# A change to a kernel

A Trainium2 kernel in Tile for eight cores. Each change is traced through the code before it is run; then its result is given, and at the end why.

## The inputs

From the reference program:

~~~python
kernel_name = 'mk_adj_resnorm_d4_adj_r2_e7fe7d'
~~~

The reference program's inputs, by name, type and shape, before any split over the cores:

~~~text
x: bfloat16 [2048, 256]
adj: bfloat16 [2048, 2048]
L0_gnn_W_sa: bfloat16 [256, 256]
L0_gnn_a_sa: bfloat16 [1, 512]
L0_gnn_W_gcnb: bfloat16 [256, 256]
L0_gnn_b_gcnb: bfloat16 [256]
L0_gnn_Wa: bfloat16 [1, 512]
L0_gnn_ba: bfloat16 [1]
L0_gnn_Wb: bfloat16 [1, 512]
L0_gnn_bb: bfloat16 [1]
L1_gnn_W: bfloat16 [8, 256, 32]
L1_gnn_b: bfloat16 [8, 32]
L2_gnn_W: bfloat16 [256, 256]
L2_gnn_b: bfloat16 [256]
L3_gnn_W: bfloat16 [256, 256]
L3_gnn_b: bfloat16 [256]
~~~

## The kernel

This version passes the check below. Parts that the changes do not touch are left out, as marked.

~~~python
from concourse import bass, mybir
from concourse.masks import make_identity
BF = mybir.dt.bfloat16
F32 = mybir.dt.float32
ALU = mybir.AluOpType
ACT = mybir.ActivationFunctionType
ENG = mybir.EngineType
C8 = ("core_a", "core_b", "hbm")
EPS = 1e-5
CC = 0.01 / 0.99
def input_shard_spec():
    return {"x": (C8, None), "adj": (C8, None)}
def kernel(tc, ins, outs):
    nc = tc.nc
    ins = {k: v[:] for k, v in ins.items()}
    out = outs[0]
    groups = [list(range(8))]
    with tc.sbuf_pool(name="sb", bufs=1) as sb, tc.psum_pool(name="ps", bufs=1) as ps:
        def S(shape, dt, name, **kw):
            return sb.tile(shape, dt, name=name, **kw)
        xg0 = [S([128, 8, 256], BF, f"xg0_{t}") for t in range(2)]
        srg = S([128, 8, 4], F32, "srg")
        hg = [S([128, 8, 256], BF, f"hg{t}") for t in range(2)]
        xg = [[S([128, 8, 256], BF, f"xg_{l}_{t}") for t in range(2)] for l in range(4)]
        sg = [[S([128, 8, 1], F32, f"sg_{l}_{t}") for t in range(2)] for l in range(3)]
        shared = [a[:] for p in sg for a in p] + [a[:] for a in xg0] + [a[:] for a in hg] + [srg[:]] + [a[:] for p in xg for a in p]
        ones = S([128, 128], BF, "ones")
        nc.vector.memset(ones[:], 1.0)
        nc.scalar.preload_act_table_set("exp_and_others")
        epst = S([128, 1], F32, "epst")
        nc.vector.memset(epst[:], EPS)
        eps4 = S([128, 1], F32, "eps4")
        nc.vector.memset(eps4[:], 4 * EPS)
        four = S([128, 1], BF, "four")
        nc.vector.memset(four[:], 4.0)
        mhalf = S([128, 1], F32, "mhalf")
        nc.vector.memset(mhalf[:], -0.5)
        x_own = S([128, 2, 256], BF, "x_own")
        nc.sync.dma_start(out=x_own[:], in_=ins["x"].rearrange("(t p) d -> p t d", p=128))
        wsa = S([128, 2, 256], BF, "wsa")
        nc.sync.dma_start(out=wsa[:], in_=ins["L0_gnn_W_sa"].rearrange("(h p) e -> p h e", p=128))
        a_row = S([1, 512], BF, "a_row")
        nc.scalar.dma_start(out=a_row[:], in_=ins["L0_gnn_a_sa"])
        wrow = S([8, 128], BF, "wrow")
        adjn = [S([128, 2, 512], BF, f"adjn{g}") for g in range(4)]
        adj_v = ins["adj"].rearrange("(t p) m -> p t m", p=128)
        def adj_ld(eng, g):
            eng.dma_start(out=adjn[g][:], in_=adj_v[:, :, g * 512 : (g + 1) * 512])
        adj_ld(nc.sync, 0)
        adj_ld(nc.sync, 1)
        adj_ld(nc.sync, 2)
        bab = S([128, 2], BF, "bab")
        nc.sync.dma_start(out=bab[:, 0:1], in_=ins["L0_gnn_ba"].partition_broadcast(128))
        nc.sync.dma_start(out=bab[:, 1:2], in_=ins["L0_gnn_bb"].partition_broadcast(128))
        nc.sync.dma_start(out=wrow[0:4, :], in_=ins["L0_gnn_Wa"].rearrange("o (k p) -> (o k) p", p=128))
        nc.sync.dma_start(out=wrow[4:8, :], in_=ins["L0_gnn_Wb"].rearrange("o (k p) -> (o k) p", p=128))
        babf = S([128, 2], F32, "babf")
        wg = S([128, 2, 258], BF, "wg")
        bg = S([128, 256], BF, "bg")
        w1 = S([128, 2, 256], BF, "w1")
        w2n = S([128, 2, 256], BF, "w2n")
        w3n = S([128, 2, 256], BF, "w3n")
        b1 = S([128, 256], BF, "b1")
        b2 = S([128, 256], BF, "b2")
        b3 = S([128, 256], BF, "b3")
        ident = S([128, 128], BF, "ident")
        make_identity(nc, ident[:])
        onesd = S([128, 128], BF, "onesd")
        nc.gpsimd.memset(onesd[:], -1.0 / 256)
        EN = {ENG.PE, ENG.DVE, ENG.Activation, ENG.Pool, ENG.SP}
        with tc.collective(replica_groups=groups, shared_outs=shared, sems=19) as cc, tc.manual_schedule(engines=EN):
            sems = list(cc.sems)
            def bcast(i, dst, src, pat):
                inc = cc.remote_dma_broadcast_einops(dst, src, remote_sem=sems[i], repeat=pat)
                cc.wait_inc(sems[i], inc, acquire=[dst])
            dmy = ps.tile([128, 512], F32, name="dmy", tag="dmy", bufs=1)
            def warm(n, dst=dmy):
                for _ in range(n):
                    nc.tensor.matmul(dst[:], lhsT=ones[:, 0:128], rhs=ones[:, 0:1].to_broadcast([128, 512]), start=True, stop=True, skip_group_check=True)
            def PT(shape, dt, name, tag, bufs):
                return ps.tile(shape, dt, name=name, tag=tag, bufs=bufs)
            aT = S([128, 16, 256], BF, "aT")
            tps = []
            def adj_t(g):
                tp = PT([128, 4, 256], BF, "tp", "tp", 2)
                tps.append(tp)
                for j in range(4):
                    for t in range(2):
                        nc.tensor.transpose(tp[:, j, t * 128 : (t + 1) * 128], adjn[g][:, t, j * 128 : (j + 1) * 128], ident[:])
            def adj_c(eng, g):
                (nc.scalar.copy if eng else nc.vector.tensor_copy)(aT[:, g * 4 : g * 4 + 4, :], tps[g][:])
            warm(5)
            a_ps = PT([128, 512], F32, "a_ps", "y", 2)
            nc.tensor.matmul(a_ps[:], lhsT=ones[0:1, 0:128], rhs=a_row[:], start=True, stop=True)
            xT_ps = PT([128, 2, 256], BF, "xT_ps", "acc1", 1)
            for t in range(2):
                for h in range(2):
                    nc.tensor.transpose(xT_ps[:, h, t * 128 : (t + 1) * 128], x_own[:, t, h * 128 : (h + 1) * 128], ident[:])
            xT = S([128, 2, 256], BF, "xT")
            nc.scalar.copy(xT[:], xT_ps[:])
            bcast(1, xg0[0][:], x_own[:, 0, :], "R p d -> S p R d")
            vf = S([128, 2, 2], F32, "vf")
            junk = S([128, 256], F32, "junk")
            vc = S([128, 2, 1], BF, "vc")
            vl = S([128, 2, 128], BF, "vl")
            def vec(s):
                for h in range(2):
                    nc.vector.scalar_tensor_tensor(
                        out=junk[:], in0=wsa[:, h, :], scalar=1.0, in1=a_ps[:, (1 - s) * 256 : (2 - s) * 256],
                        op0=ALU.mult, op1=ALU.mult, accum_out=vf[:, h, s : s + 1],
                    )
            vec(0)
            nc.vector.tensor_copy(vc[:], vf[:, :, 0:1])
            warm(1)
            adj_t(0)
            sr_ps = PT([128, 2], F32, "sr_ps", "y", 2)
            k = 0
            for t in range(2):
                for h in range(2):
                    nc.tensor.matmul(sr_ps[:, t : t + 1], lhsT=xT[:, h, t * 128 : (t + 1) * 128], rhs=vc[:, h, :], start=(k == 0), stop=(k == 3), skip_group_check=True)
                    k += 1
            sr = S([128, 2, 2], F32, "sr")
            nc.scalar.activation(sr[:, 1, :], sr_ps[:], ACT.Exp, scale=-0.01)
            nc.scalar.activation(sr[:, 0, :], sr_ps[:], ACT.Copy, scale=-1.0)
            adj_ld(nc.scalar, 3)
            bcast(0, srg[:], sr[:].rearrange("p a t -> p (a t)"), "R p f -> S p R f")
            bcast(2, xg0[1][:], x_own[:, 1, :], "R p d -> S p R d")
            nc.gpsimd.memset(wg[0:1, 0, 0:1], 0.0)
            nc.sync.dma_start(out=wg[:, :, 0:256], in_=ins["L0_gnn_W_gcnb"].rearrange("(h p) e -> p h e", p=128))
            nc.sync.dma_start(out=bg[:], in_=ins["L0_gnn_b_gcnb"].partition_broadcast(128))
            for h in range(2):
                nc.sync.dma_start(out=w1[:, h].rearrange("p (h e) -> p h e", h=8), in_=ins["L1_gnn_W"].rearrange("h (k p) e -> k p h e", p=128)[h])
            nc.sync.dma_start(out=b1[:], in_=ins["L1_gnn_b"].rearrange("h e -> (h e)").partition_broadcast(128))
            for h in range(2):
                nc.sync.dma_start(out=w2n[:, h], in_=ins["L2_gnn_W"].rearrange("(h p) e -> p h e", p=128)[:, h])
            for h in range(2):
                nc.sync.dma_start(out=w3n[:, h], in_=ins["L3_gnn_W"].rearrange("(h p) e -> p h e", p=128)[:, h])
            nc.sync.dma_start(out=b2[:], in_=ins["L2_gnn_b"].partition_broadcast(128))
            nc.sync.dma_start(out=b3[:], in_=ins["L3_gnn_b"].partition_broadcast(128))
            vec(1)
            adj_c(0, 0)
            for h in range(2):
                nc.vector.tensor_scalar(vl[:, h, :], ones[:, 0:128], vf[:, h, 1:2], None, op0=ALU.mult)
            adj_t(1)
            adj_c(1, 1)
            h_ps = PT([128, 2, 256], F32, "h_ps", "dmy", 1)
            for t in range(2):
                for h in range(2):
                    nc.tensor.matmul(h_ps[:, t, :], lhsT=xT[:, h, t * 128 : (t + 1) * 128], rhs=wsa[:, h, :], start=(t == 0 and h == 0), stop=(t == 1 and h == 1), skip_group_check=True)
            h_own = S([128, 2, 256], BF, "h_own")
            for t in range(2):
                (nc.scalar.copy if t else nc.vector.tensor_copy)(h_own[:, t, :], h_ps[:, t, :])
                bcast(17 + t, hg[t][:], h_own[:, t, :], "R p d -> S p R d")
            x2 = S([128, 2, 256], BF, "x2")
            for t in range(2):
                nc.gpsimd.tensor_scalar(x2[:, t, :], x_own[:, t, :], 2.0, None, op0=ALU.mult)
            sl_ps = PT([128, 256], F32, "sl_ps", "sl", 1)
            for h in range(2):
                nc.tensor.matmul(sl_ps[:], lhsT=vl[:, h, :], rhs=xT[:, h, :], start=(h == 0), stop=(h == 1))
            accA = [PT([128, 264], F32, f"accA{t}", f"acc{t}", 1) for t in range(2)]
            lhs0 = lambda kk: xg0[kk // 8][:, kk % 8, :]
            def mm(acc, lhs, rhsT, t, ks, first, last):
                for i, (kk, c) in enumerate(ks):
                    for h in range(2):
                        nc.tensor.matmul(
                            acc[:, h * 128 : (h + 1) * 128], lhsT=lhs(kk)[:, h * 128 : (h + 1) * 128], rhs=rhsT[:, c, t * 128 : (t + 1) * 128],
                            start=(first and i == 0 and h == 0), stop=(last and i == len(ks) - 1 and h == 1), skip_group_check=True,
                        )
            KS = [[(t2 * 8 + r, r * 2 + t2) for r in range(8)] for t2 in range(2)]
            for t in range(2):
                mm(accA[t], lhs0, aT, t, KS[0][:2], True, False)
            for t in range(2):
                mm(accA[t], lhs0, aT, t, KS[0][2:4], False, False)
            adj_t(2)
            for t in range(2):
                mm(accA[t], lhs0, aT, t, KS[1][:4], False, False)
            def degrees(a, b):
                for kk in range(a, b):
                    for t in range(2):
                        nc.tensor.matmul(
                            dg_ps[:, t : t + 1], lhsT=aT[:, kk, t * 128 : (t + 1) * 128], rhs=ones[:, 0:1],
                            start=(t == 0 and kk == 0), stop=(t == 1 and kk == 15), skip_group_check=True,
                        )
            vx = S([128, 2, 3], BF, "vx")
            tab = S([128, 2, 2], F32, "tab")
            epn = S([128, 2], F32, "epn")
            eT = S([128, 16, 256], BF, "eT")
            qm = S([128, 16, 256], BF, "qm")
            ex = S([128, 16, 256], BF, "ex")
            def e_exp(a, b):
                for kk in range(a, b):
                    nc.scalar.activation(ex[:, kk, :], sl_ps[:], ACT.Exp, scale=-0.99, bias=srg[:, kk // 2, kk % 2 : kk % 2 + 1])
            def e_qm(a, b):
                for kk in range(a, b):
                    nc.vector.tensor_scalar(qm[:, kk, :], aT[:, kk, :], 0.0, srg[:, kk // 2, 2 + kk % 2 : 3 + kk % 2], op0=ALU.not_equal, op1=ALU.mult)
            def e_min(g, eng=nc.vector, a=None, b=None):
                a, b = (a, b) if b else (g * 4, g * 4 + 4)
                eng.tensor_tensor(eT[:, a:b, :], ex[:, a:b, :], qm[:, a:b, :], op=ALU.min)
            e_exp(0, 14)
            e_qm(0, 5)
            adj_c(0, 2)
            e_qm(5, 8)
            e_min(0)
            e_qm(8, 10)
            mm(accA[0], lhs0, aT, 0, KS[0][4:6] + KS[1][4:6], False, False)
            adj_t(3)
            wr_ps = PT([128, 8], BF, "wr_ps", "y", 2)
            nc.tensor.transpose(wr_ps[:], wrow[:], ident[0:8, 0:8])
            mm(accA[1], lhs0, aT, 1, KS[0][4:6] + KS[1][4:6], False, False)
            accE = [PT([128, 264], F32, f"accE{t}", "tp", 2) for t in range(2)]
            KN = [(t2 * 8 + r, r * 2 + t2) for r in range(8) for t2 in range(2)]
            def mme(t, ks, first=False):
                for i, (kk, c) in enumerate(ks):
                    nc.tensor.matmul(
                        accE[t][:, 0:256], lhsT=eT[:, c, t * 128 : (t + 1) * 128], rhs=hg[kk // 8][:, kk % 8, :],
                        start=(first and i == 0), stop=False, skip_group_check=True,
                    )
            adj_c(0, 3)
            e_qm(10, 12)
            wrs = S([128, 8], BF, "wrs")
            nc.vector.tensor_copy(wrs[:], wr_ps[:])
            wv = wrs[:].rearrange("p (w k) -> p k w", w=2)
            for h in range(2):
                nc.gpsimd.tensor_copy(vx[:, h, 0:2], wv[:, 2 + h])
                nc.gpsimd.tensor_copy(wg[:, h, 256:258], wv[:, h])
            nc.gpsimd.tensor_copy(vx[:, :, 2:3], vf[:, :, 1:2])
            nc.gpsimd.tensor_copy(babf[:], bab[:])
            e_min(1)
            e_qm(12, 16)
            mme(0, [KN[0], KN[2]], True)
            for t in range(2):
                mm(accA[t], lhs0, aT, t, KS[0][6:] + KS[1][6:], False, True)
            def evac(eng, acc, name):
                s = S([128, 256], BF, name, tag="accs", bufs=4)
                if eng == 0:
                    nc.vector.tensor_copy(s[:], acc[:, 0:256])
                else:
                    nc.scalar.copy(s[:], acc[:, 0:256])
                return s
            sm_ps = PT([128, 2, 3], F32, "sm_ps", "y", 2)
            k = 0
            for t in range(2):
                for h in range(2):
                    nc.tensor.matmul(sm_ps[:, t, :], lhsT=xT[:, h, t * 128 : (t + 1) * 128], rhs=vx[:, h, :], start=(k == 0), stop=(k == 3), skip_group_check=True)
                    k += 1
            sA = [None, None]
            for t in range(2):
                sA[t] = evac(1, accA[t], f"sA{t}")
                e_exp(14 + t, 15 + t)
                if t == 0:
                    nc.scalar.activation(epn[:], sm_ps[:, :, 2], ACT.Exp, scale=0.01)
            nc.vector.tensor_tensor(tab[:], sm_ps[:, :, 0:2], babf[:].unsqueeze(1).to_broadcast([128, 2, 2]), op=ALU.add)
            e_min(2)
            deg = S([128, 2], F32, "deg")
            wmn = S([128, 2], F32, "wmn")
            bst = S([128, 6], F32, "bst")
            bmv = S([128, 2], F32, "bmv")
            epd = S([128, 2], F32, "epd")
            nc.gpsimd.tensor_scalar(epn[:], epn[:], 4 * EPS, None, op0=ALU.mult)
            tb = S([128, 2, 256], BF, "tb")
            att = S([128, 2, 2], F32, "att")
            cst = S([128, 2, 2], F32, "cst")
            rc0 = S([128, 2], F32, "rc0")
            rcb = S([128, 2], F32, "rcb")
            yb = [None, None]
            def post_a(t):
                yb[t] = PT([128, 258], F32, f"yb{t}", "y", 2)
                for h in range(2):
                    nc.tensor.matmul(yb[t][:], lhsT=sA[t][:, h * 128 : (h + 1) * 128], rhs=wg[:, h, :], start=(h == 0), stop=(t == 1 and h == 1), skip_group_check=True)
                if t == 0:
                    nc.tensor.matmul(yb[t][:, 0:256], lhsT=ident[:], rhs=bg[:], start=False, stop=True, skip_group_check=True)
            def gate_in(t):
                nc.vector.tensor_tensor(cst[:, t, :], yb[t][:, 256:258], tab[:, t, :], op=ALU.add)
                nc.scalar.activation(att[:, t, :], cst[:, t, :], ACT.Tanh, scale=0.5)
            def gate_c(t):
                nc.vector.tensor_scalar(cst[:, t, :], att[:, t, :], 1.0, 1e-9, op0=ALU.add, op1=ALU.max)
            def gate(t):
                if t:
                    gate_c(t)
                nc.vector.reciprocal(rc0[:, t : t + 1], cst[:, t, 0:1])
                if t == 0:
                    gate_in(1)
                nc.vector.scalar_tensor_tensor(out=rcb[:, t : t + 1], in0=rc0[:, t : t + 1], scalar=0.25, in1=cst[:, t, 1:2], op0=ALU.mult, op1=ALU.mult)
            dn_ps = [PT([128, 1], F32, f"dn_ps{t}", ("sl", "dmy")[t], 1) for t in range(2)]
            dinv = S([128, 2], F32, "dinv")
            ca = S([128, 2], F32, "ca")
            sc = S([128, 2], F32, "sc")
            ybb = S([128, 256], F32, "ybb")
            def den(t, a, b):
                for kk, c in KN[a:b]:
                    nc.tensor.matmul(dn_ps[t][:], lhsT=eT[:, c, t * 128 : (t + 1) * 128], rhs=four[:], start=(c == 0), stop=(c == 15), skip_group_check=True)
            def gate_den(t):
                if t == 1:
                    nc.vector.tensor_tensor(ybb[:], yb[1][:, 0:256], bg[:], op=ALU.add)
                nc.vector.tensor_scalar(sc[:, t : t + 1], dn_ps[t][:], epn[:, t : t + 1], rcb[:, t : t + 1], op0=ALU.add, op1=ALU.mult)
                tbs(t)
            def gate_inv(t, step):
                if step == 0:
                    nc.vector.tensor_scalar(dinv[:, t : t + 1], dn_ps[t][:], epn[:, t : t + 1], rc0[:, t : t + 1], op0=ALU.add, op1=ALU.mult)
                else:
                    nc.vector.reciprocal(ca[:, t : t + 1], dinv[:, t : t + 1])
            def tbs(t):
                nc.scalar.activation(tb[:, t, :], ybb[:] if t else yb[t][:, 0:256], ACT.Copy, scale=sc[:, t : t + 1])
            wn = [w2n, w3n]
            wnc = [S([128, 2, 256], BF, f"wnc{i}") for i in range(2)]
            wst = S([128, 4, 6], F32, "wst")
            wmv = S([128, 4, 2], F32, "wmv")
            def w_mean(step, i, h):
                j = 2 * i + h
                if step == 0:
                    nc.vector.bn_stats(wst[:, j, :], wn[i][:, h, :])
                elif step == 1:
                    nc.vector.bn_aggr(wmv[:, j, :], wst[:, j, :])
                else:
                    (nc.vector if i else nc.gpsimd).tensor_scalar(wnc[i][:, h, :], wn[i][:, h, :], wmv[:, j, 0:1], None, op0=ALU.subtract)
            mme(0, [KN[1], KN[3], KN[4]])
            post_a(0)
            gate_in(0)
            e_min(3, nc.vector, 12, 14)
            gate_c(0)
            e_min(3, nc.vector, 14, 16)
            mme(0, KN[5:8])
            post_a(1)
            gate(0)
            den(0, 0, 12)
            mme(0, KN[8:11])
            den(0, 12, 16)
            gate_den(0)
            gate_inv(0, 0)
            gate_inv(0, 1)
            gate(1)
            mme(0, KN[11:])
            den(1, 0, 12)
            th = [S([128, 256], BF, f"th{t}") for t in range(2)]
            u0 = [S([128, 256], BF, f"u0_{t}") for t in range(2)]
            def send(l, t, u):
                bcast(3 + 2 * l + t, xg[l][t][:], u[:], "R p d -> S p R d")
            def send_s(l, t, sc):
                bcast(11 + 2 * l + t, sg[l][t][:], sc[:], "R p f -> S p R f")
            w1c = S([128, 2, 256], BF, "w1c")
            wT = [S([128, 2, 256], BF, f"wT{i}") for i in range(2)]
            wp = PT([128, 2, 2, 256], BF, "wp", "sl", 1)
            def w_t(i):
                for oh in range(2):
                    for ih in range(2):
                        nc.tensor.transpose(wp[:, i, ih, oh * 128 : (oh + 1) * 128], wnc[i][:, oh, ih * 128 : (ih + 1) * 128], ident[:])
            degd = S([128, 2], F32, "degd")
            idd = S([128, 2], F32, "idd")
            eid = S([128, 2], F32, "eid")
            sqd = S([128, 2], F32, "sqd")
            def post_e(t):
                nc.tensor.matmul(accE[t][:, 0:256], lhsT=ident[:], rhs=tb[:, t, :], start=False, stop=True, skip_group_check=True)
                nc.scalar.activation(th[t][:], accE[t][:, 0:256], ACT.Tanh, scale=ca[:, t : t + 1])
            def ln0(t):
                nc.vector.tensor_tensor(u0[t][:], th[t][:], x2[:, t, :], op=ALU.add)
                send(0, t, u0[t])
            mv = [[S([128, 2], F32, f"mv{l}_{t}") for t in range(2)] for l in range(4)]
            rs = [[S([128, 1], F32, f"rs{l}_{t}") for t in range(2)] for l in range(4)]
            aS = [S([128, 8, 256], BF, f"aS{t}") for t in range(2)]
            def sc_pool(l, t, r, n):
                hs = slice(n * 128, (n + 1) * 128)
                nc.gpsimd.tensor_scalar(aS[t][:, r, hs], aT[:, 2 * r + t, hs], sg[l - 1][t][:, r, :], None, op0=ALU.mult)
            def sc1(l, t, r):
                if l != 2 and (t, r) == (1, 6):
                    for n in range(2 if l == 3 else 1):
                        sc_pool(l, t, r, n)
                elif r % 4 == 3:
                    nc.scalar.activation(aS[t][:, r, :], aT[:, 2 * r + t, :], ACT.Copy, scale=sg[l - 1][t][:, r, :])
                else:
                    nc.vector.tensor_scalar(aS[t][:, r, :], aT[:, 2 * r + t, :], sg[l - 1][t][:, r, :], None, op0=ALU.mult)
            def scale_a(l, t, ra, rb):
                for r in range(ra, rb):
                    if l == 2 or (t, r) != (0, 6) and (l, t, r) != (3, 0, 3):
                        sc1(l, t, r)
            def stats(l, t, src):
                st = S([128, 6], F32, f"st{l}_{t}")
                if l == 0 and t == 1:
                    for r in range(2):
                        sc1(1, 0, r)
                    for n in range(2):
                        sc_pool(1, 0, 6, n)
                if l == 2 and t == 1:
                    sc1(3, 0, 0)
                    sc1(3, 0, 1)
                nc.vector.bn_stats(st[:], src)
                if (l, t) == (0, 0):
                    gate_inv(1, 0)
                if l == 2 and t == 1:
                    sc1(3, 0, 2)
                if l < 2 and t == 1:
                    sc1(l + 1, 0, 0 if l else 2)
                nc.vector.bn_aggr(mv[l][t][:], st[:])
                if (l, t) == (0, 0):
                    gate_inv(1, 1)
            def rstd0(t):
                if t == 0:
                    vv = S([128, 1], F32, f"vv{t}")
                    nc.vector.tensor_scalar(vv[:], mv[0][t][:, 1:2], 4 * EPS, None, op0=ALU.add)
                    nc.gpsimd.tensor_tensor(rs[0][t][:], vv[:], mhalf[:], op=ALU.pow)
                else:
                    nc.scalar.activation(rs[0][t][:], mv[0][t][:, 1:2], ACT.Abs_reciprocal_sqrt, bias=eps4[:])
                send_s(0, t, rs[0][t])
            mme(1, KN[:1], True)
            post_e(0)
            den(1, 12, 16)
            gate_den(1)
            ln0(0)
            stats(0, 0, u0[0][:])
            rstd0(0)
            mme(1, KN[1:])
            post_e(1)
            w_mean(0, 0, 0)
            w_mean(1, 0, 0)
            w_mean(2, 0, 0)
            w_mean(0, 0, 1)
            w_mean(1, 0, 1)
# ... lines 417 to 420 left out
            w_mean(2, 0, 1)
            dg_ps = PT([128, 2], F32, "dg_ps", "dmy", 1)
            degrees(0, 8)
            w1m = PT([128, 256], F32, "w1m", "tp", 2)
            for h in range(2):
                nc.tensor.matmul(w1m[:], lhsT=onesd[:], rhs=w1[:, h, :], start=(h == 0), stop=(h == 1))
            degrees(8, 16)
            bb = [[b1, b1], [S([128, 256], F32, f"bb2_{t}") for t in range(2)], [S([128, 256], F32, f"bb3_{t}") for t in range(2)]]
            def neg_mean(eng, t):
                eng.tensor_scalar(nmr[t][:], mv[2][t][:, 0:1], rsl[t][:], -1.0, op0=ALU.mult, op1=ALU.mult)
            nmr = [S([128, 1], F32, f"nmr{t}") for t in range(2)]
            def resid(l, t, u, sc, split=False):
                tmp = S([128, 256], F32, f"tmp{l}_{t}")
                if l == 3:
                    nc.scalar.activation(tmp[:], u, ACT.Identity, scale=sc[:], bias=nmr[t][:])
                else:
                    nc.vector.tensor_scalar(tmp[:], u, mv[l - 1][t][:, 0:1], sc[:], op0=ALU.subtract, op1=ALU.mult)
                return tmp if split else resid_b(l, t, tmp)
            def resid2(t, u, sc):
                rr = S([128, 256], BF, f"r2_{t}")
                nc.vector.scalar_tensor_tensor(out=rr[:], in0=u, scalar=sc[:], in1=bb[1][t][:], op0=ALU.mult, op1=ALU.add)
                return rr
            def resid_b(l, t, tmp):
                rr = S([128, 256], BF, f"r{l}_{t}")
                nc.gpsimd.tensor_tensor(rr[:], tmp[:], bb[l - 1][t][:], op=ALU.add)
                return rr
            uu, rsl = u0, rs[0]
            for l in range(1, 4):
                cur = xg[l - 1]
                yprev = y if l > 1 else None
                acc = [PT([128, 264], F32, f"acc{l}_{t}", f"acc{t}", 1) for t in range(2)]
                y = [PT([128, 256], F32, f"yy{l}_{t}", "y", 2) for t in range(2)] if l < 3 else [a[:, 0:256] for a in acc]
                def mml(n, t, rs_, first, last):
                    for i, r in enumerate(rs_):
                        if l == 3:
                            nc.tensor.matmul(
                                y[n], lhsT=aS[t][:, r, n * 128 : (n + 1) * 128], rhs=cur[t][:, r, :],
                                start=(first and i == 0), stop=(last and i == len(rs_) - 1), skip_group_check=True,
                            )
                            continue
                        for h in range(2):
                            nc.tensor.matmul(
                                acc[n][:, h * 128 : (h + 1) * 128], lhsT=cur[t][:, r, h * 128 : (h + 1) * 128], rhs=aS[t][:, r, n * 128 : (n + 1) * 128],
                                start=(first and i == 0 and h == 0), stop=(last and i == len(rs_) - 1 and h == 1), skip_group_check=True,
                            )
                RO = [0, 1, 2, 4, 6, 5, 3, 7] if l == 1 else [0, 1, 2, 4, 5, 6, 3, 7] if l == 2 else [0, 1, 2, 3, 4, 5, 6, 7]
                NB = 7
                rr = [None, None]
                scale_a(l, 0, (3, 1, 3)[l - 1], 8)
                src = [v[:] for v in uu] if l < 3 else [v[:] for v in yprev]
                if l == 1:
                    rr[0] = resid(l, 0, src[0], rsl[0], split=True)
                    nc.vector.tensor_scalar(degd[:], dg_ps[:], 1e-8, None, op0=ALU.add)
                    nc.vector.tensor_copy(deg[:], dg_ps[:])
# ... lines 475 to 509 left out
                def ident_r(t):
                    nc.tensor.matmul(y[t][:], lhsT=ident[:], rhs=rr[t][:], start=(l < 3), stop=False, skip_group_check=True)
# ... lines 512 to 522 left out
                def wmm(t, s):
                    if t == 0 and l == 2:
                        ident_r(t)
                    for h in range(2):
                        rhs = w1c[:, h, :] if l == 1 else wT[l - 2][:, h, :]
                        nc.tensor.matmul(y[t][:], lhsT=s[:, h * 128 : (h + 1) * 128], rhs=rhs, start=False, stop=(h == 1), skip_group_check=True)
                def rT_in(t):
                    for h in range(2):
                        nc.tensor.transpose(rT_ps[t][:, h], (rr if l == 2 else [rr2])[t][:, h * 128 : (h + 1) * 128], ident[:])
                    if t:
                        nc.scalar.copy(rT[t][:], rT_ps[t])
                def v_r(t):
                    for h in range(2):
                        nc.tensor.matmul(vp[t][:], lhsT=rT[t][:, h, :], rhs=wT[1][:, h, :], start=(h == 0), stop=False, skip_group_check=True)
                def v_s(t, s):
                    for h in range(2):
                        nc.tensor.matmul(vp[t][:], lhsT=s[:, h * 128 : (h + 1) * 128], rhs=w23[:, h, :], start=False, stop=(h == 1), skip_group_check=True)
# ... lines 540 to 547 left out
                def ev(t):
                    nc.scalar.copy(un[t][:], y[t][:] if l == 1 else vp[t][:])
                    send(l, t, un[t])
                def rstd(t):
                    nc.scalar.activation(
                        rs[l][t][:], mv[l][t][:, 1:2], ACT.Abs_reciprocal_sqrt,
                        scale=degd[:, t : t + 1] if l == 2 else 1.0, bias=epst[:] if l == 1 else epd[:, t : t + 1],
                    )
                    if l < 3:
                        send_s(l, t, rs[l][t])
                def rstd_q(t):
                    nc.scalar.activation(rq[t][:], mv[2][t][:, 1:2], ACT.Abs_reciprocal_sqrt, scale=idd[:, t : t + 1], bias=eid[:, t : t + 1])
                def fin(t):
                    nc.scalar.activation(un[t][:], y[t][:], ACT.Copy, scale=rs[l][t][:])
                    send(l, t, un[t])
# ... lines 563 to 663 left out
~~~

## The check

Each version is built for the chip and then run in the instruction-level simulator with its race detector on. The run must end, and the outputs must be finite and agree with the reference within bounds. A version can fail by a data race, a semaphore race, a deadlock, NaN or inf, wrong values, a read of memory that it has not written, or a refusal by the build. The simulator fills memory that was never written with NaN and refuses most reads of bytes that still belong to an earlier tile. Tile gives a tile its slot at its first write; tiles of one tag take their slots in the order in which the code first writes them, while other ready work may be reordered; a deadlock over slots is found when the kernel is built.

## Change 1, to the kernel above

~~~diff
--- before.py
+++ after.py
@@ -18,12 +18,12 @@
     with tc.sbuf_pool(name="sb", bufs=1) as sb, tc.psum_pool(name="ps", bufs=1) as ps:
         def S(shape, dt, name, **kw):
             return sb.tile(shape, dt, name=name, **kw)
-        xg0 = [S([128, 8, 256], BF, f"xg0_{t}") for t in range(2)]
+        gg = [S([128, 8, 258], BF, f"gg{t}") for t in range(2)]
         srg = S([128, 8, 4], F32, "srg")
         hg = [S([128, 8, 256], BF, f"hg{t}") for t in range(2)]
         xg = [[S([128, 8, 256], BF, f"xg_{l}_{t}") for t in range(2)] for l in range(4)]
         sg = [[S([128, 8, 1], F32, f"sg_{l}_{t}") for t in range(2)] for l in range(3)]
-        shared = [a[:] for p in sg for a in p] + [a[:] for a in xg0] + [a[:] for a in hg] + [srg[:]] + [a[:] for p in xg for a in p]
+        shared = [a[:] for p in sg for a in p] + [a[:] for a in gg] + [a[:] for a in hg] + [srg[:]] + [a[:] for p in xg for a in p]
         ones = S([128, 128], BF, "ones")
         nc.vector.memset(ones[:], 1.0)
         nc.scalar.preload_act_table_set("exp_and_others")
@@ -41,21 +41,19 @@
         nc.sync.dma_start(out=wsa[:], in_=ins["L0_gnn_W_sa"].rearrange("(h p) e -> p h e", p=128))
         a_row = S([1, 512], BF, "a_row")
         nc.scalar.dma_start(out=a_row[:], in_=ins["L0_gnn_a_sa"])
+        wg = S([128, 2, 258], BF, "wg")
+        nc.scalar.dma_start(out=wg[:, :, 0:256], in_=ins["L0_gnn_W_gcnb"].rearrange("(h p) e -> p h e", p=128))
         wrow = S([8, 128], BF, "wrow")
+        nc.scalar.dma_start(out=wrow[0:4, :], in_=ins["L0_gnn_Wa"].rearrange("o (k p) -> (o k) p", p=128))
+        nc.scalar.dma_start(out=wrow[4:8, :], in_=ins["L0_gnn_Wb"].rearrange("o (k p) -> (o k) p", p=128))
         adjn = [S([128, 2, 512], BF, f"adjn{g}") for g in range(4)]
         adj_v = ins["adj"].rearrange("(t p) m -> p t m", p=128)
-        def adj_ld(eng, g):
-            eng.dma_start(out=adjn[g][:], in_=adj_v[:, :, g * 512 : (g + 1) * 512])
-        adj_ld(nc.sync, 0)
-        adj_ld(nc.sync, 1)
-        adj_ld(nc.sync, 2)
+        for g in range(4):
+            nc.sync.dma_start(out=adjn[g][:], in_=adj_v[:, :, g * 512 : (g + 1) * 512])
         bab = S([128, 2], BF, "bab")
         nc.sync.dma_start(out=bab[:, 0:1], in_=ins["L0_gnn_ba"].partition_broadcast(128))
         nc.sync.dma_start(out=bab[:, 1:2], in_=ins["L0_gnn_bb"].partition_broadcast(128))
-        nc.sync.dma_start(out=wrow[0:4, :], in_=ins["L0_gnn_Wa"].rearrange("o (k p) -> (o k) p", p=128))
-        nc.sync.dma_start(out=wrow[4:8, :], in_=ins["L0_gnn_Wb"].rearrange("o (k p) -> (o k) p", p=128))
         babf = S([128, 2], F32, "babf")
-        wg = S([128, 2, 258], BF, "wg")
         bg = S([128, 256], BF, "bg")
         w1 = S([128, 2, 256], BF, "w1")
         w2n = S([128, 2, 256], BF, "w2n")
@@ -98,11 +96,15 @@
                     nc.tensor.transpose(xT_ps[:, h, t * 128 : (t + 1) * 128], x_own[:, t, h * 128 : (h + 1) * 128], ident[:])
             xT = S([128, 2, 256], BF, "xT")
             nc.scalar.copy(xT[:], xT_ps[:])
-            bcast(1, xg0[0][:], x_own[:, 0, :], "R p d -> S p R d")
+            wr_ps = PT([128, 8], BF, "wr_ps", "acc0", 1)
+            nc.tensor.transpose(wr_ps[:], wrow[:], ident[0:8, 0:8])
             vf = S([128, 2, 2], F32, "vf")
             junk = S([128, 256], F32, "junk")
             vc = S([128, 2, 1], BF, "vc")
             vl = S([128, 2, 128], BF, "vl")
+            vx = S([128, 2, 3], BF, "vx")
+            tab = S([128, 2, 2], F32, "tab")
+            epn = S([128, 2], F32, "epn")
             def vec(s):
                 for h in range(2):
                     nc.vector.scalar_tensor_tensor(
@@ -110,9 +112,11 @@
                         op0=ALU.mult, op1=ALU.mult, accum_out=vf[:, h, s : s + 1],
                     )
             vec(0)
+            wv = wr_ps[:].rearrange("p (w k) -> p k w", w=2)
+            nc.vector.tensor_copy(wg[:, :, 256:258], wv[:, 0:2])
             nc.vector.tensor_copy(vc[:], vf[:, :, 0:1])
+            nc.vector.tensor_copy(vx[:, :, 0:2], wv[:, 2:4])
             warm(1)
-            adj_t(0)
             sr_ps = PT([128, 2], F32, "sr_ps", "y", 2)
             k = 0
             for t in range(2):
@@ -122,11 +126,16 @@
             sr = S([128, 2, 2], F32, "sr")
             nc.scalar.activation(sr[:, 1, :], sr_ps[:], ACT.Exp, scale=-0.01)
             nc.scalar.activation(sr[:, 0, :], sr_ps[:], ACT.Copy, scale=-1.0)
-            adj_ld(nc.scalar, 3)
             bcast(0, srg[:], sr[:].rearrange("p a t -> p (a t)"), "R p f -> S p R f")
-            bcast(2, xg0[1][:], x_own[:, 1, :], "R p d -> S p R d")
-            nc.gpsimd.memset(wg[0:1, 0, 0:1], 0.0)
-            nc.sync.dma_start(out=wg[:, :, 0:256], in_=ins["L0_gnn_W_gcnb"].rearrange("(h p) e -> p h e", p=128))
+            g_ps = [PT([128, 258], F32, f"g_ps{t}", ("acc1", "sl")[t], 1) for t in range(2)]
+            g_own = S([128, 2, 258], BF, "g_own")
+            for t in range(2):
+                for h in range(2):
+                    nc.tensor.matmul(g_ps[t][:], lhsT=xT[:, h, t * 128 : (t + 1) * 128], rhs=wg[:, h, :], start=(h == 0), stop=(h == 1))
+            for t in range(2):
+                nc.scalar.copy(g_own[:, t, :], g_ps[t][:])
+                bcast(1 + t, gg[t][:], g_own[:, t, :], "R p d -> S p R d")
+            nc.gpsimd.memset(bg[0:1, 0:1], 0.0)
             nc.sync.dma_start(out=bg[:], in_=ins["L0_gnn_b_gcnb"].partition_broadcast(128))
             for h in range(2):
                 nc.sync.dma_start(out=w1[:, h].rearrange("p (h e) -> p h e", h=8), in_=ins["L1_gnn_W"].rearrange("h (k p) e -> k p h e", p=128)[h])
@@ -137,10 +146,12 @@
                 nc.sync.dma_start(out=w3n[:, h], in_=ins["L3_gnn_W"].rearrange("(h p) e -> p h e", p=128)[:, h])
             nc.sync.dma_start(out=b2[:], in_=ins["L2_gnn_b"].partition_broadcast(128))
             nc.sync.dma_start(out=b3[:], in_=ins["L3_gnn_b"].partition_broadcast(128))
+            adj_t(0)
             vec(1)
+            for h in range(2):
+                nc.scalar.activation(vl[:, h, :], ones[:, 0:128], ACT.Copy, scale=vf[:, h, 1:2])
+            nc.gpsimd.tensor_copy(vx[:, :, 2:3], vf[:, :, 1:2])
             adj_c(0, 0)
-            for h in range(2):
-                nc.vector.tensor_scalar(vl[:, h, :], ones[:, 0:128], vf[:, h, 1:2], None, op0=ALU.mult)
             adj_t(1)
             adj_c(1, 1)
             h_ps = PT([128, 2, 256], F32, "h_ps", "dmy", 1)
@@ -157,23 +168,26 @@
             sl_ps = PT([128, 256], F32, "sl_ps", "sl", 1)
             for h in range(2):
                 nc.tensor.matmul(sl_ps[:], lhsT=vl[:, h, :], rhs=xT[:, h, :], start=(h == 0), stop=(h == 1))
-            accA = [PT([128, 264], F32, f"accA{t}", f"acc{t}", 1) for t in range(2)]
-            lhs0 = lambda kk: xg0[kk // 8][:, kk % 8, :]
-            def mm(acc, lhs, rhsT, t, ks, first, last):
-                for i, (kk, c) in enumerate(ks):
-                    for h in range(2):
+            adj_t(2)
+            sm_ps = PT([128, 2, 3], F32, "sm_ps", "y", 2)
+            k = 0
+            for t in range(2):
+                for h in range(2):
+                    nc.tensor.matmul(sm_ps[:, t, :], lhsT=xT[:, h, t * 128 : (t + 1) * 128], rhs=vx[:, h, :], start=(k == 0), stop=(k == 3), skip_group_check=True)
+                    k += 1
+            nc.gpsimd.tensor_copy(babf[:], bab[:])
+            adj_t(3)
+            yb = [PT([128, 264], F32, f"yb{t}", f"acc{t}", 1) for t in range(2)]
+            def mma(ks, first=False, last=False):
+                for t in range(2):
+                    for i, (kk, c) in enumerate(ks):
                         nc.tensor.matmul(
-                            acc[:, h * 128 : (h + 1) * 128], lhsT=lhs(kk)[:, h * 128 : (h + 1) * 128], rhs=rhsT[:, c, t * 128 : (t + 1) * 128],
-                            start=(first and i == 0 and h == 0), stop=(last and i == len(ks) - 1 and h == 1), skip_group_check=True,
+                            yb[t][:, 0:258], lhsT=aT[:, c, t * 128 : (t + 1) * 128], rhs=gg[kk // 8][:, kk % 8, :],
+                            start=(first and i == 0), stop=(last and t == 1 and i == len(ks) - 1), skip_group_check=True,
                         )
+                    if last and t == 0:
+                        nc.tensor.matmul(yb[t][:, 0:256], lhsT=ident[:], rhs=bg[:], start=False, stop=True, skip_group_check=True)
             KS = [[(t2 * 8 + r, r * 2 + t2) for r in range(8)] for t2 in range(2)]
-            for t in range(2):
-                mm(accA[t], lhs0, aT, t, KS[0][:2], True, False)
-            for t in range(2):
-                mm(accA[t], lhs0, aT, t, KS[0][2:4], False, False)
-            adj_t(2)
-            for t in range(2):
-                mm(accA[t], lhs0, aT, t, KS[1][:4], False, False)
             def degrees(a, b):
                 for kk in range(a, b):
                     for t in range(2):
@@ -181,9 +195,6 @@
                             dg_ps[:, t : t + 1], lhsT=aT[:, kk, t * 128 : (t + 1) * 128], rhs=ones[:, 0:1],
                             start=(t == 0 and kk == 0), stop=(t == 1 and kk == 15), skip_group_check=True,
                         )
-            vx = S([128, 2, 3], BF, "vx")
-            tab = S([128, 2, 2], F32, "tab")
-            epn = S([128, 2], F32, "epn")
             eT = S([128, 16, 256], BF, "eT")
             qm = S([128, 16, 256], BF, "qm")
             ex = S([128, 16, 256], BF, "ex")
@@ -196,17 +207,17 @@
             def e_min(g, eng=nc.vector, a=None, b=None):
                 a, b = (a, b) if b else (g * 4, g * 4 + 4)
                 eng.tensor_tensor(eT[:, a:b, :], ex[:, a:b, :], qm[:, a:b, :], op=ALU.min)
+            nc.scalar.activation(epn[:], sm_ps[:, :, 2], ACT.Exp, scale=0.01)
+            nc.gpsimd.tensor_scalar(epn[:], epn[:], 4 * EPS, None, op0=ALU.mult)
             e_exp(0, 14)
-            e_qm(0, 5)
+            e_qm(0, 4)
             adj_c(0, 2)
-            e_qm(5, 8)
+            nc.vector.tensor_tensor(tab[:], sm_ps[:, :, 0:2], babf[:].unsqueeze(1).to_broadcast([128, 2, 2]), op=ALU.add)
+            e_qm(4, 8)
+            adj_c(0, 3)
             e_min(0)
-            e_qm(8, 10)
-            mm(accA[0], lhs0, aT, 0, KS[0][4:6] + KS[1][4:6], False, False)
-            adj_t(3)
-            wr_ps = PT([128, 8], BF, "wr_ps", "y", 2)
-            nc.tensor.transpose(wr_ps[:], wrow[:], ident[0:8, 0:8])
-            mm(accA[1], lhs0, aT, 1, KS[0][4:6] + KS[1][4:6], False, False)
+            e_qm(8, 12)
+            e_min(1)
             accE = [PT([128, 264], F32, f"accE{t}", "tp", 2) for t in range(2)]
             KN = [(t2 * 8 + r, r * 2 + t2) for r in range(8) for t2 in range(2)]
             def mme(t, ks, first=False):
@@ -215,21 +226,6 @@
                         accE[t][:, 0:256], lhsT=eT[:, c, t * 128 : (t + 1) * 128], rhs=hg[kk // 8][:, kk % 8, :],
                         start=(first and i == 0), stop=False, skip_group_check=True,
                     )
-            adj_c(0, 3)
-            e_qm(10, 12)
-            wrs = S([128, 8], BF, "wrs")
-            nc.vector.tensor_copy(wrs[:], wr_ps[:])
-            wv = wrs[:].rearrange("p (w k) -> p k w", w=2)
-            for h in range(2):
-                nc.gpsimd.tensor_copy(vx[:, h, 0:2], wv[:, 2 + h])
-                nc.gpsimd.tensor_copy(wg[:, h, 256:258], wv[:, h])
-            nc.gpsimd.tensor_copy(vx[:, :, 2:3], vf[:, :, 1:2])
-            nc.gpsimd.tensor_copy(babf[:], bab[:])
-            e_min(1)
-            e_qm(12, 16)
-            mme(0, [KN[0], KN[2]], True)
-            for t in range(2):
-                mm(accA[t], lhs0, aT, t, KS[0][6:] + KS[1][6:], False, True)
             def evac(eng, acc, name):
                 s = S([128, 256], BF, name, tag="accs", bufs=4)
                 if eng == 0:
@@ -237,50 +233,30 @@
                 else:
                     nc.scalar.copy(s[:], acc[:, 0:256])
                 return s
-            sm_ps = PT([128, 2, 3], F32, "sm_ps", "y", 2)
-            k = 0
-            for t in range(2):
-                for h in range(2):
-                    nc.tensor.matmul(sm_ps[:, t, :], lhsT=xT[:, h, t * 128 : (t + 1) * 128], rhs=vx[:, h, :], start=(k == 0), stop=(k == 3), skip_group_check=True)
-                    k += 1
-            sA = [None, None]
-            for t in range(2):
-                sA[t] = evac(1, accA[t], f"sA{t}")
-                e_exp(14 + t, 15 + t)
-                if t == 0:
-                    nc.scalar.activation(epn[:], sm_ps[:, :, 2], ACT.Exp, scale=0.01)
-            nc.vector.tensor_tensor(tab[:], sm_ps[:, :, 0:2], babf[:].unsqueeze(1).to_broadcast([128, 2, 2]), op=ALU.add)
-            e_min(2)
+            mma(KS[0][:4], True)
+            mma(KS[0][4:6])
+            mma(KS[1][:6])
+            mma(KS[0][6:] + KS[1][6:], last=True)
             deg = S([128, 2], F32, "deg")
             wmn = S([128, 2], F32, "wmn")
             bst = S([128, 6], F32, "bst")
             bmv = S([128, 2], F32, "bmv")
             epd = S([128, 2], F32, "epd")
-            nc.gpsimd.tensor_scalar(epn[:], epn[:], 4 * EPS, None, op0=ALU.mult)
             tb = S([128, 2, 256], BF, "tb")
             att = S([128, 2, 2], F32, "att")
             cst = S([128, 2, 2], F32, "cst")
             rc0 = S([128, 2], F32, "rc0")
             rcb = S([128, 2], F32, "rcb")
-            yb = [None, None]
-            def post_a(t):
-                yb[t] = PT([128, 258], F32, f"yb{t}", "y", 2)
-                for h in range(2):
-                    nc.tensor.matmul(yb[t][:], lhsT=sA[t][:, h * 128 : (h + 1) * 128], rhs=wg[:, h, :], start=(h == 0), stop=(t == 1 and h == 1), skip_group_check=True)
-                if t == 0:
-                    nc.tensor.matmul(yb[t][:, 0:256], lhsT=ident[:], rhs=bg[:], start=False, stop=True, skip_group_check=True)
             def gate_in(t):
                 nc.vector.tensor_tensor(cst[:, t, :], yb[t][:, 256:258], tab[:, t, :], op=ALU.add)
                 nc.scalar.activation(att[:, t, :], cst[:, t, :], ACT.Tanh, scale=0.5)
             def gate_c(t):
                 nc.vector.tensor_scalar(cst[:, t, :], att[:, t, :], 1.0, 1e-9, op0=ALU.add, op1=ALU.max)
-            def gate(t):
-                if t:
-                    gate_c(t)
-                nc.vector.reciprocal(rc0[:, t : t + 1], cst[:, t, 0:1])
-                if t == 0:
-                    gate_in(1)
-                nc.vector.scalar_tensor_tensor(out=rcb[:, t : t + 1], in0=rc0[:, t : t + 1], scalar=0.25, in1=cst[:, t, 1:2], op0=ALU.mult, op1=ALU.mult)
+            def gate(t, step):
+                if step == 0:
+                    nc.vector.reciprocal(rc0[:, t : t + 1], cst[:, t, 0:1])
+                else:
+                    nc.vector.scalar_tensor_tensor(out=rcb[:, t : t + 1], in0=rc0[:, t : t + 1], scalar=0.25, in1=cst[:, t, 1:2], op0=ALU.mult, op1=ALU.mult)
             dn_ps = [PT([128, 1], F32, f"dn_ps{t}", ("sl", "dmy")[t], 1) for t in range(2)]
             dinv = S([128, 2], F32, "dinv")
             ca = S([128, 2], F32, "ca")
@@ -313,24 +289,32 @@
                     nc.vector.bn_aggr(wmv[:, j, :], wst[:, j, :])
                 else:
                     (nc.vector if i else nc.gpsimd).tensor_scalar(wnc[i][:, h, :], wn[i][:, h, :], wmv[:, j, 0:1], None, op0=ALU.subtract)
-            mme(0, [KN[1], KN[3], KN[4]])
-            post_a(0)
-            gate_in(0)
-            e_min(3, nc.vector, 12, 14)
-            gate_c(0)
-            e_min(3, nc.vector, 14, 16)
-            mme(0, KN[5:8])
-            post_a(1)
-            gate(0)
-            den(0, 0, 12)
-            mme(0, KN[8:11])
-            den(0, 12, 16)
+            for t in range(2):
+                gate_in(t)
+            e_exp(14, 16)
+            e_qm(12, 14)
+            for t in range(2):
+                gate_c(t)
+            e_qm(14, 15)
+            for t in range(2):
+                gate(t, 0)
+            e_qm(15, 16)
+            for t in range(2):
+                gate(t, 1)
+            e_min(2)
+            e_min(3)
+            mme(0, KN[0:8:2], True)
+            mme(0, KN[1:8:2])
+            mme(1, KN[:4], True)
+            den(0, 0, 8)
+            mme(1, KN[4:6])
+            mme(0, KN[8:12])
+            den(0, 8, 16)
             gate_den(0)
             gate_inv(0, 0)
             gate_inv(0, 1)
-            gate(1)
-            mme(0, KN[11:])
-            den(1, 0, 12)
+            mme(0, KN[12:])
+            den(1, 0, 16)
             th = [S([128, 256], BF, f"th{t}") for t in range(2)]
             u0 = [S([128, 256], BF, f"u0_{t}") for t in range(2)]
             def send(l, t, u):
@@ -400,14 +384,13 @@
                 else:
                     nc.scalar.activation(rs[0][t][:], mv[0][t][:, 1:2], ACT.Abs_reciprocal_sqrt, bias=eps4[:])
                 send_s(0, t, rs[0][t])
-            mme(1, KN[:1], True)
+            mme(1, KN[6:7])
             post_e(0)
-            den(1, 12, 16)
             gate_den(1)
             ln0(0)
             stats(0, 0, u0[0][:])
             rstd0(0)
-            mme(1, KN[1:])
+            mme(1, KN[7:])
             post_e(1)
             w_mean(0, 0, 0)
             w_mean(1, 0, 0)
~~~

### Trace

1. Hunks in order.
   - `xg0` becomes `gg[t]` [128,8,258] bf16, listed in `shared`.
   - `wg` and `wrow` loads move to the scalar queue, and all four `adjn` loads go on sync.
   - `wr_ps` moves from tag "y" to "acc0"; `vx`, `tab` and `epn` are created earlier.
   - DVE fills `wg[:, :, 256:258]` and `vx[:, :, 0:2]` from PSUM.
   - `adj_t(0)` moves later. `g_ps` (tags "acc1", "sl") and `g_own` are new, sent on sems 1 and 2.
   - The gating memset moves from `wg` to `bg`.
   - `vl` moves to ScalarE and the `vx` column 2 copy moves up.
   - `sm_ps` moves up. `mma` into `yb` (tags acc0/acc1) replaces `mm`, `evac` and `post_a`.
   - `e_exp`, `e_qm`, `e_min`, `gate`, `mme` and `den` are regrouped.

2. PSUM space. Tags are dmy 1, y 2, acc0 1, acc1 1, sl 1, tp 2, which is 8 banks as before. `g_ps` is 258*4 = 1032 bytes and `yb` is 264*4 = 1056 bytes, so each fits a 2048-byte bank and each matmul has at most 258 columns, under 512. In SBUF, `gg` adds 64 bytes in total and `g_own` 1032, while `wrs` goes away. Growth is small.

3. `wg` and `wrow`: who writes them before the reads? The DMA fills `wg[:, :, 0:256]` and DVE fills 256:258, so the matmul's `rhs=wg[:, h, :]` has all 258 columns. `wv` has index (k,w) at column w*4+k. `wv[:, 0:2]` is [128,2,2], matching `wg[:, :, 256:258]`, with the same values as the old `wv[:, h]`. `wv[:, 2:4]` matches the old `wv[:, 2 + h]`. The source is now PSUM bf16. The Trainium skill's PSUM page allows VectorE reads of any dtype at a multiple of the element size. GpSimd does not touch `wr_ps`; its remaining copies read `vf` and `bab` in SBUF. All legal.

4. Does the distributed product agree? Old: accA = xᵀAᵀ, then times W. New: `g_own` = x W, and `mma` uses `lhsT=aT[:, c, t*128...]`, `rhs=gg[kk // 8][:, kk % 8, :]`.
   - For kk=0, c=0: rank 0, t2=0. For kk=13 (t2=1, r=5), c=11. For kk=15, c=15. The pairing of rank r and half t2 with global block r*2+t2 is the old one.
   - The ks lists hold 4, 2, 6 and 2+2 entries, so each of the 16 blocks enters once.
   - `start` is set only on the first matmul of each `yb[t]`, in separate banks, over all 258 columns.
   - The bias goes in for t=0 by `rhs=bg[:]`, and for t=1 by `ybb`, as before. The gate columns 256:258 receive no bias, as before.
   - Rounding now falls on xW instead of on Ax. Each is one bf16 rounding, and the later sum is fp32.

5. Do the broadcasts hold? `bcast(1 + t, gg[t][:], g_own[:, t, :], ...)` uses sems 1 and 2, freed by the removed sends. Sem 0 stays with `srg`, 3 to 16 with `xg`/`sg`, and 17 and 18 with `hg`, so none is shared. The payload of 516 bytes per partition is odd-looking, but `srg` sends 16 and `sg` 4 through the same call, and `inc` comes from the call. `gg` is acquired through `acquire=[dst]`. `g_own` halves are disjoint and written once.

6. Slots in write order.
   - acc1: `xT_ps` (freed by the ScalarE `xT` copy), `g_ps0` (freed by `nc.scalar.copy(g_own...)`), `yb1`, then layer 1. The `xT` copy is also an input of `g_ps0`, so no cycle.
   - acc0: `wr_ps` (freed by two DVE copies), `yb0`.
   - sl: `g_ps1`, `sl_ps`, `dn_ps0`, `wp`.
   - y: `a_ps`, `sr_ps`, `sm_ps`, then `yy`. `sm_ps` needs a slot; `sr_ps` is freed by ScalarE and `a_ps` by `vec(1)`, both earlier in the text.
   - tp: four `tp`, `accE0`, `accE1`, `w1m`. `accE0` is first written in `mme(0, KN[0:8:2], True)`, `accE1` in `mme(1, KN[:4], True)`, after `adj_c(0,3)`.

7. Could an in-order engine wait on its own later work? TensorE runs g, adj_t(0), adj_t(1), h_ps, sl_ps, adj_t(2), sm_ps, adj_t(3), mma.
   - adj_t(2) needs `adj_c(0, 0)` on DVE, which follows `vec(1)` and needs only adj_t(0).
   - adj_t(3) needs `adj_c(1, 1)` on ScalarE, behind `vl`, which needs `vec(1)`.
   - `sm_ps` needs `vx` column 2 from Pool, behind the sends of `g_own` and then `vec(1)`.
   - The last `mma` needs `adj_c(0, 3)`. On DVE that is preceded by `tab`, which needs `sm_ps` and `babf`, and by `e_qm(4, 8)`, which needs `adj_c(1, 1)` and `srg`; none of these needs `mma`.
   The chain is acyclic.

8. Does `dn_ps0` overwrite a live `sl_ps`? The last readers are `e_exp(14, 16)` on ScalarE, now behind both gate tanh. Those need `yb`, finished by `mma` before any `den` on TensorE. `e_exp` is written before `den(0, 0, 8)`, and the slot release covers it. `dn_ps1` takes "dmy" after `h_ps`, long copied. No cycle.

9. Coverage of the attention part.
   - `e_exp` covers 0–13 and 14–15. `e_qm` covers 0–4, 4–8, 8–12, 12–14, 14 and 15. `e_min` runs groups 0 to 3, each after its inputs.
   - `mme(0)` uses KN 0,2,4,6, then 1,3,5,7, then 8–11 and 12–15. `mme(1)` uses 0–3, 4–5, 6, 7–15. Each has 16 terms and one start.
   - `den(0)` is 0–8 then 8–16; `den(1)` is 0–16, before `gate_den(1)`.
   - `post_e(1)` follows all of `mme(1)`.

10. Gates: `gate_in`, `gate_c`, `gate(t, 0)`, `gate(t, 1)` keep the formulas. `rc0` and `rcb` for both t exist before `gate_den` and `gate_inv`. `epn` is now Exp on ScalarE and then the Pool product, both ahead of use. ScalarE and DVE both read the `sm_ps` bank, which the automatic same-bank serialising between engines orders. `h_ps` is read the same way.

11. The gating memset: `bg[0:1, 0:1]` is written by Pool, then the DMA covers the whole of `bg`. Write-after-write is tracked, and `mma(last)` and `ybb` read after the DMA. The old `wg` memset left with its DMA, so no late zero lands in `wg`.

12. Left-out lines 417–420, 475–509, 512–522, 540–547 and 563–663 cannot be checked. `evac`, which they may use, is kept. The removed names `xg0`, `mm`, `sA` and `post_a` have no remaining use in the printed lines.

13. Weighing: no step leaves a fault standing. The riskiest access is the reuse of banks acc0, acc1 and sl by `wr_ps` and `g_ps` ahead of `yb` and `sl_ps`. It closes with the two DVE copies from `wv` and `nc.scalar.copy(g_own[:, t, :], g_ps[t][:])`, all issued without needing the later tiles. The forecast is that the version passes, with the remaining doubt on the 516-byte broadcast and the unseen lines.

Verdict before the run: it passes the check (chance of passing: 86 in 100).

### Result

The version passed the check.

## Why change 1 passed

A near version read memory that it had not written, or went out of bounds:

~~~text
concourse.bass_interp.WorkerFailure: Worker process crashed during simulation: 2 (exit code 1), 3 (exit code 1), 4 (exit code 1), 5 (exit code 1), 6 (exit code 1), 7 (exit code 1), 8 (exit code 1)
Worker 2 raised RuntimeError: Attempt to read data for sbuf tensor aT_173 (id: 50) accessed memory that's uninitialized
(The other workers' errors are in this exception's `raised`, and on stderr.)
~~~

From that version to this one:

~~~diff
--- before.py
+++ after.py
@@ -189,7 +189,4 @@
                         nc.tensor.matmul(yb[t][:, 0:256], lhsT=ident[:], rhs=bg[:], start=False, stop=True, skip_group_check=True)
             KS = [[(t2 * 8 + r, r * 2 + t2) for r in range(8)] for t2 in range(2)]
-            mma(KS[0][:4], True)
-            mma(KS[0][4:6])
-            mma(KS[1][:6])
             def degrees(a, b):
                 for kk in range(a, b):
@@ -237,4 +234,7 @@
                     nc.scalar.copy(s[:], acc[:, 0:256])
                 return s
+            mma(KS[0][:4], True)
+            mma(KS[0][4:6])
+            mma(KS[1][:6])
             mma(KS[0][6:] + KS[1][6:], last=True)
             deg = S([128, 2], F32, "deg")
~~~

The order of `aT` writes and reads could most easily have broken. In the passing version `mma(KS[0][4:6])` reads blocks c = 8 and 10, and `mma(KS[1][:6])` reads c = 1, 3, 5, 7, 9, 11. Blocks 8 to 11 are written by `adj_c(0, 2)`, and 12 to 15 by `adj_c(0, 3)`. Both calls stand after the `KS` line and before all four `mma` calls, so each read has an earlier writer in the code for Tile to make it wait on.

The near version had three of the calls directly after the `KS` line, ahead of `adj_c(0, 2)`. `mma(KS[0][:4], True)` was still sound there: c = 0, 2, 4, 6 come from `adj_c(0, 0)` and `adj_c(1, 1)`. The next call reads block 8 with no writer before it, so Tile has no dependency to wait on. The message names `aT_173` as uninitialized; it gives no slice, so block 8 is the likely one, as the first unwritten block in code order.

The deciding rule comes from the code and the message: Tile orders a read only behind a write that the code has already issued. On a chip the near version would likely read stale bytes there; not run.

The trace in hindsight. Step 7 came nearest to the deciding point with "The last `mma` needs `adj_c(0, 3)`", but used it only to look for a cycle. No step set `adj_c(0, 2)` before `mma(KS[0][4:6])` and `mma(KS[1][:6])`, which read blocks 8 to 11, and step 13 named bank reuse as the riskiest access instead. The counts hold: 4 + 2 + 6 + 4 = 16 blocks, and 258 * 2 = 516 bytes. The run settles in the simulator the doubt about the 516-byte broadcast and, as a whole, the left-out lines that step 12 could not check.

To carry over. When matmuls over a buffer filled in groups are moved or regrouped, list the block indices that each call reads and check that the copy writing each block stands earlier in the code.
